# A change to a kernel

A Trainium2 kernel in raw Bass. Each change is traced through the code before it is run; then its result is given, and at the end why.

## The inputs

The reference program's inputs, by name, type and shape:

~~~text
L0_attn_x: float32 [16, 256, 128]
L0_attn_Wq: float32 [128, 1024]
L0_attn_bq: float32 [1024]
L0_attn_Wk: float32 [128, 1024]
L0_attn_bk: float32 [1024]
L0_attn_Wv: float32 [128, 1024]
L0_attn_bv: float32 [1024]
L0_attn_Wo: float32 [1024, 128]
L0_ffn_router_w: float32 [8, 128]
L0_ffn_router_b: float32 [8]
L0_ffn_gate_w: float32 [8, 512, 128]
L0_ffn_up_w: float32 [8, 512, 128]
L0_ffn_down_w: float32 [8, 128, 512]
L1_attn_w_dk: float32 [128, 128]
L1_attn_b_dk: float32 [128]
L1_attn_w_dv: float32 [128, 128]
L1_attn_b_dv: float32 [128]
L1_attn_w_uk: float32 [128, 128]
L1_attn_b_uk: float32 [128]
L1_attn_w_uv: float32 [128, 128]
L1_attn_b_uv: float32 [128]
L1_attn_w_o: float32 [128, 128]
L1_attn_b_o: float32 [128]
L1_ffn_router_w: float32 [128, 8]
L1_ffn_router_b: float32 [8]
L1_ffn_w1: float32 [8, 128, 256]
L1_ffn_b1: float32 [8, 256]
L1_ffn_w2: float32 [8, 256, 128]
L1_ffn_b2: float32 [8, 128]
L1_ffn_sw1: float32 [2, 128, 256]
L1_ffn_sb1: float32 [2, 256]
L1_ffn_sw2: float32 [2, 256, 128]
L1_ffn_sb2: float32 [2, 128]
~~~

## The kernel

This version passes the check below. Parts that the changes do not touch are left out, as marked.

~~~python
from contextlib import ExitStack
import concourse.bass as bass
from concourse import mybir
F32 = mybir.dt.float32
F32R = mybir.dt.float32r
BF16 = mybir.dt.bfloat16
I32 = mybir.dt.int32
U32 = mybir.dt.uint32
ALU = mybir.AluOpType
ACT = mybir.ActivationFunctionType
AX = mybir.AxisListType
P = 128
B, T = 16, 256
NT = B * T
QB = T // P
GT = 512
NG = NT // GT
GB = GT // P
# ... lines 19 to 22 left out
HP = H0 // 2
E0, F0 = 8, 512
FB0 = F0 // P
W0C = 2 * F0 + FB0 * P
# ... lines 27 to 32 left out
XW = P + 4
NB = 2 * NT // P + E0 - 1
STRIDE = NT + GT
IDLE = E0 * STRIDE
BR = 2 * P
XROWS = IDLE + E0 * BR
YROWS = 2 * NT + 2 * E0 * BR + 1
TAB = NB + 1
NB1 = 2 * NT // BR + E0 - 1
NTL = NT // P
RC = dict(iota=(0, E0), eoff=(8, E0), base=(16, E0), rb0=(24, E0), tri=(32, E0 * E0), thr=(96, NTL), jj=(128, TAB),
          tok=(128 + TAB, NTL), thr1=(128 + TAB + NTL, NT // BR))
RCW = 128 + TAB + NTL + NT // BR
class Counter:
    def __init__(self, eng, sem):
        self.eng, self.sem, self.base, self.per, self.k, self.i = eng, sem, 0, 0, 0, None
    def loop(self, i, per, first=0):
        assert self.i is None
        self.base, self.k, self.i, self.per = self.base + self.k - first * per, 0, i, per
        assert self.base >= 0, self.base
    def end(self, count):
        assert self.k == self.per, (self.k, self.per)
        self.base, self.k, self.i = self.base + self.per * count, 0, None
    def value(self):
        v = self.base + self.k
        return v if self.i is None else self.i * self.per + v
    def done(self, ins):
        self.k += 1
        ins.then_inc(self.sem, 1)
        self.eng.wait_ge(self.sem, self.value())
    def done_apart(self, ins, spare):
        self.done(ins)
        self.eng.memset(spare, 0.0)
# ... lines 66 to 69 left out
class Shared:
    pass
def attention0(nc, ctx, g, d):
    sb = lambda name, shape, dt=F32: ctx.enter_context(nc.sbuf_tensor("a0_" + name, shape, dt))
    g.sems = []
    def sem(name):
        g.sems.append(nc.alloc_semaphore("a0_" + name))
        return g.sems[-1]
# ... lines 78 to 82 left out
    wo = sb("wo", [P, HP, P])
# ... lines 84 to 87 left out
    xin = sb("xin", [P, QB, P])
    xres = sb("xres", [P, QB, P])
# ... lines 90 to 99 left out
    ot = sb("ot", [P, HP, T])
    w32 = ot[:].rearrange("p (a h) t -> p a (h t)", a=2)
    res = sb("res", [P, QB, P])
    stats = sb("stats", [P, QB, 6])
    mv = sb("mv", [P, QB, 2])
    veps = sb("veps", [P, QB])
    rstd = sb("rstd", [P, QB])
    halfs = sb("halfs", [P, QB])
    one = sb("one", [P, 1])
    nrm = sb("nrm", [P, QB, XW])
# ... lines 110 to 122 left out
    before = sb("before", [P, P], F32R)
# ... lines 124 to 126 left out
    QK = g.psum[:, 6, :]
    VO = g.psum[:, 7, :]
    loaded_c, loaded_w, x_in = sem("loaded_c"), sem("loaded_w"), sem("x_in")
    consts, w_split = sem("consts"), sem("w_split")
    xtr_ps, xt_act, xt_done = sem("xtr_ps"), sem("xt_act"), sem("xt_done")
    qk_ps, qk_done, v_ps, v_done = sem("qk_ps"), sem("qk_done"), sem("v_ps"), sem("v_done")
    sc_ps, nmx_done, exp_done, prob_done = sem("sc_ps"), sem("nmx_done"), sem("exp_done"), sem("prob_done")
    pt_ps, pt_done, pv_ps, ot_done = sem("pt_ps"), sem("pt_done"), sem("pv_ps"), sem("ot_done")
    y_ps, res_done, xres_done = sem("y_ps"), sem("res_done"), sem("xres_done")
    var_done, rstd_done, nrm_done = sem("var_done"), sem("rstd_done"), sem("nrm_done")
    ntr_ps, nt_act, nt_done = sem("ntr_ps"), sem("nt_act"), sem("nt_done")
# ... lines 138 to 145 stand in the diff
    CONSTS = 8
    SCATTERS = 2 * QB * 16
    rc = lambda name: g.rc[:, RC[name][0]:sum(RC[name])]
    x_d = d["x"].rearrange("b (q p) f -> b p q f", p=P)
    with nc.Block() as block:
        @block.sync
        def _(sp):
            sp.dma_start(xin[:], x_d[0]).then_inc(x_in, 16)
# ... lines 154 to 156 left out
            sp.dma_start(wo[:], d["wo"].rearrange("(h p) n -> p h n", p=P)).then_inc(loaded_c, 16)
            sp.dma_start(g.rc[:], d["rc"]).then_inc(loaded_c, 16)
            sp.dma_start(rw32[:], d["r0w"]).then_inc(loaded_c, 16)
            sp.dma_start(before32[:], d["before"]).then_inc(loaded_c, 16)
            sp.dma_start(g.xs[IDLE:XROWS].rearrange("(p r) f -> p (r f)", p=P), d["fill_idle"]).then_inc(zeroed, 16)
            def clear(c):
                for e in range(E0):
                    at = c * GT + e * STRIDE
                    rows = g.xs[bass.ds(at, GT)] if not isinstance(c, int) else g.xs[at:at + GT]
                    sp.dma_start(rows.rearrange("(p r) f -> p (r f)", p=P), d["fill"][e]).then_inc(zeroed, 16)
            clear(0)
            def loads(j, last=False):
                sp.wait_ge(zeroed, j * (E0 * 16) + (E0 + 1) * 16)
                clear(j + 1)
                for half in range(2):
                    i = j * 2 + half
# ... lines 173 to 182 stand in the diff
        @block.scalar
        def _(act):
            act.dma_start(g.ident[:], d["ident"]).then_inc(loaded_c, 16)
# ... lines 186 to 189 left out
            def activations():
                nc.scalar.activation(xt[:], QK[:, 0:T], ACT.Copy).then_inc(xt_act, 1)
                nc.scalar.activation(xt_h[:], QK[:, 0:T], ACT.Copy).then_inc(xt_act, 1)
            def exps(slot, h):
                for q in range(QB):
                    at = slice(0, P) if q == 0 else slice(P, SW)
                    last = nc.scalar.activation(prob[:, slot, h, at], S[:, 2 * slot + h, at], ACT.Exp,
                                                bias=nmx[:, slot, q, h:h + 1],
                                                accum_out=lsum[:, slot, h, q:q + 1])
                last.then_inc(exp_done, 1)
            act.wait_ge(xtr_ps, 1)
            activations()
            act.wait_ge(nmx_done, 1)
            exps(0, 0)
            exps(0, 1)
            act.sem_inc(ot_done, 1)
            def routed_columns(n):
                act.wait_ge(ntr_ps, n)
                nc.scalar.activation(xr_h[:], QK[:, 0:T], ACT.Copy).then_inc(nt_act, 1)
# ... lines 209 to 237 stand in the diff
        def _(pool):
            nc.gpsimd.memset(halfs[:], -0.5).then_inc(init, 1)
            nc.gpsimd.memset(one[:], 1.0).then_inc(init, 1)
            nc.gpsimd.memset(nrm[:], 0.0).then_inc(init, 1)
            pool.wait_ge(init, 3)
            pool.sem_inc(stage_free, 2)
            pool.sem_inc(kept, 1)
            pool.wait_ge(loaded_c, CONSTS * 16)
            nc.gpsimd.tensor_copy(g.cum[:, QB * 2, :], rc("base")).then_inc(pool_cum, 1)
            def residual_input(i, first):
                pool.wait_ge(x_in, i * 16 + 16)
                if not first:
                    pool.wait_ge(res_done, i)
                nc.gpsimd.tensor_tensor(xres[:], xin[:], one[:].unsqueeze(2).to_broadcast([P, QB, P]), ALU.mult
                                        ).then_inc(xres_done, 1)
# ... lines 253 to 274 left out
            def running_counts(n):
# ... lines 276 to 279 left out
                pool.wait_ge(oh_done, n)
                for k in range(QB * 2):
                    pool.wait_ge(pool_cum, chain + 1 + k)
                    nc.gpsimd.tensor_tensor(g.cum[:, k + 1, :], g.cum[:, k, :].bitcast(F32), oh[:, k, :].bitcast(F32),
                                            ALU.add).then_inc(pool_cum, 1)
                pool.wait_ge(pool_cum, chain + 1 + QB * 2)
                pool.sem_inc(cum_done, 1)
            def scatter_rows(n, q):
                for k in (2 * q, 2 * q + 1):
                    nc.gpsimd.indirect_dma_start(g.xs, bass.IndirectOffsetOnAxis(ap=idx[:, k:k + 1], axis=0),
                                                 nrm[:, q, :], None).then_inc(scattered, 16)
            def scale(slot, n):
                pool.wait_ge(rl_done, n)
                for q, at in enumerate((slice(0, P), slice(P, SW))):
                    last = nc.gpsimd.tensor_tensor(prob[:, slot, 0, at], prob[:, slot, 0, at],
                                                   rl[:, slot, 0, q:q + 1].to_broadcast(prob[:, slot, 0, at].shape), ALU.mult)
# ... lines 296 to 306 stand in the diff
                        residual_input(i, first)
                    if hp == 2 and not first:
                        keep_rows(i)
                    if hp == 3:
                        weights_high(i, half, j)
                    if hp == 4:
                        weights_low(i, half)
                    if hp == 5 and not first:
                        running_counts(i)
                    if hp == 7 and not first:
                        pool.wait_ge(zeroed, (j + half) * (E0 * 16) + 16)
                        pool.wait_ge(idx_done, i)
                        pool.sem_inc(may_scatter, 1)
                        pool.wait_ge(named, i)
                        pool.sem_inc(may_scatter, 1)
                        scatter_rows(i, 0)
# ... lines 323 to 331 stand in the diff
            running_counts(B)
            pool.wait_ge(zeroed, (B // 2 + 1) * (E0 * 16) + 16)
            pool.wait_ge(idx_done, B)
# ... lines 335 to 339 left out
        def _(dve):
# ... lines 341 to 354 left out
            def evac_qk(hp, n):
                dve.wait_ge(qk_ps, n)
                nc.vector.tensor_scalar(qkt[:, hp % 2, 0, :], QK[:, 0:T], bias[:, 0, hp % HP:hp % HP + 1], SCALE, ALU.add, ALU.mult)
                nc.vector.tensor_scalar(qkt[:, hp % 2, 1, :], QK[:, T:2 * T], bias[:, 1, hp % HP:hp % HP + 1], None, ALU.add
                                        ).then_inc(qk_done, 1)
            def evac_v(hp, n):
                dve.wait_ge(v_ps, n)
                nc.vector.tensor_copy(v[:, hp % 4], VO[:, 0:QB * P].rearrange("p (q n) -> p q n", q=QB)
                                      ).then_inc(v_done, 1)
            def maxima(slot, n):
                dve.wait_ge(sc_ps, n)
                nc.vector.reduce_max(nmx[:, slot, 0, :], S[:, 2 * slot:2 * slot + 2, 0:P], AX.X, negate=True)
                nc.vector.reduce_max(nmx[:, slot, 1, :], S[:, 2 * slot:2 * slot + 2, P:SW], AX.X, negate=True).then_inc(nmx_done, 1)
            def normalise(slot, h, n):
                dve.wait_ge(exp_done, n)
                if h == 0:
                    nc.vector.reciprocal(rl[:, slot, h, :], lsum[:, slot, h, :]).then_inc(rl_done, 1)
                    return
                chain.done(nc.vector.reciprocal(rl[:, slot, h, :], lsum[:, slot, h, :]))
                nc.vector.tensor_scalar(prob[:, slot, h, 0:P], prob[:, slot, h, 0:P], rl[:, slot, h, 0:1], None, ALU.mult)
                nc.vector.tensor_scalar(prob[:, slot, h, P:SW], prob[:, slot, h, P:SW], rl[:, slot, h, 1:2], None,
                                        ALU.mult).then_inc(prob_done, 1)
            def residual(n):
                dve.wait_ge(y_ps, n)
                dve.wait_ge(xres_done, n)
# ... lines 380 to 397 stand in the diff
                dve.wait_ge(nt_act, n)
                nc.vector.tensor_tensor(xr_l[:], QK[:, 0:T], xr_h[:].bitcast(F32), ALU.subtract).then_inc(nt_done, 1)
            def logits(n):
                dve.wait_ge(lg_ps, n)
                chain.done_apart(nc.vector.tensor_tensor(lt[:], QK[:, 0:QB * E0].rearrange("p (q e) -> p q e", q=QB),
                                                         rc("rb0").unsqueeze(1).to_broadcast([P, QB, E0]), ALU.add), g.spare[:])
                dve.sem_inc(lg_done, 1)
# ... lines 405 to 411 left out
            def choices(n):
                nc.vector.tensor_tensor(g.gap[:, bass.ds(n * QB - QB, QB)], top[:, :, 0], top[:, :, 1], ALU.subtract)
                nc.vector.tensor_copy(nrm[:, :, P + 1], topi[:, :, 0])
                chain.done(nc.vector.tensor_copy(topf[:], topi[:, :, 0:2]))
                nc.vector.tensor_tensor(oh[:], rc("iota").unsqueeze(1).to_broadcast([P, QB * 2, E0]),
                                        topf[:].rearrange("p q k -> p (q k)").unsqueeze(2).to_broadcast([P, QB * 2, E0]),
                                        ALU.is_equal).then_inc(oh_done, 1)
            def slots(n):
                dve.wait_ge(rk_done, n)
# ... lines 421 to 426 stand in the diff
            evac_qk(1, 2)
            evac_v(1, 2)
            maxima(0, 1)
            evac_qk(2, 3)
            evac_v(2, 3)
# ... lines 432 to 442 stand in the diff
                        logits(i)
                    if hp == 4 and not first:
# ... lines 445 to 475 stand in the diff
                for q in range(QB):
                    last = nc.tensor.transpose(QK[:, q * P:(q + 1) * P], src[:, q, 0:P], g.ident[:])
                last.then_inc(signal, 1)
            def project_qk(hp):
                hp = hp % HP
# ... lines 481 to 491 left out
            def scores(slot, hp):
                heads = [(S[:, 2 * slot + h, :], qkt[h * DK0:(h + 1) * DK0, hp % 2, 0, :],
                          qkt[h * DK0:(h + 1) * DK0, hp % 2, 1, :]) for h in range(2)]
                for out, q, k in heads:
                    nc.tensor.matmul(out[:, 0:P], q[:, 0:P], k[:, 0:P], start=True, stop=True)
                for out, q, k in heads:
                    nc.tensor.matmul(out[:, P:SW], q[:, P:T], k, start=True, stop=False)
                for out, q, k in heads:
                    last = nc.tensor.matmul(out[:, 2 * P:SW], identb[:], mask[:], start=False, stop=True)
                last.then_inc(sc_ps, 1)
            def output(n, signal):
                pe.wait_ge(ot_done, n)
                for q in range(QB):
                    for hp in range(HP):
                        last = nc.tensor.matmul(QK[:, q * P:(q + 1) * P], ot[:, hp, q * P:(q + 1) * P], wo[:, hp, :],
                                                start=hp == 0, stop=hp == HP - 1)
                last.then_inc(signal, 1)
# ... lines 509 to 513 left out
            def ranks(n):
# ... lines 515 to 518 left out
                nc.tensor.matmul(out, g.ones[:], g.cum[:, 0:QB * 2, :].rearrange("p g e -> p (g e)"), start=False, stop=True
                                 ).then_inc(rank_ps, 1)
            pe.wait_ge(loaded_c, CONSTS * 16)
            pe.wait_ge(x_in, 16)
# ... lines 523 to 528 left out
            for s in range(2):
                pe.wait_ge(qk_done, s + 1)
                pe.wait_ge(v_done, s + 1)
# ... lines 532 to 538 stand in the diff
                    pe.wait_ge(prob_done, s + 1)
                    for h in range(2):
                        for t in range(3):
# ... lines 542 to 549 stand in the diff
                    if hp == 3 and not first:
# ... lines 551 to 562 stand in the diff
                        at = slice(h * DK0, (h + 1) * DK0)
                        nc.tensor.matmul(out[:, 0:T], v[:, hp % 4, 0, at], probt[:, hp % 2, h, 0:T], start=True, stop=False)
                    for h in range(2):
                        out = VO[h * DK0:(h + 1) * DK0, :]
# ... lines 567 to 573 left out
                        pe.wait_ge(nt_done, i)
                    if hp == 3 and not first:
# ... lines 576 to 611 stand in the diff
    act_out, hid = sb("act_out", [P, 2, F]), sb("hid", [P, 2, F])
    hid_h, hid_l = sb("hid_h", [P, 2, F], F32R), sb("hid_l", [P, 2, F], F32R)
    y_low = sb("y_low", [P, P])
# ... lines 615 to 621 stand in the diff
        "ht_ps", "hh_done", "hl_done", "down_ps", "low_done", "y_done"))
    x_in = [sem(f"x_in{k}") for k in range(SLOTS)]
# ... lines 624 to 634 left out
    def after(eng, signal, n):
        if not isinstance(n, int) or n > 0:
            eng.wait_ge(signal, n)
    with nc.Block() as block:
        @block.sync
        def _(sp):
            def load(j, u):
                at = in_at[0:1, bass.ds(j, 1)] if not isinstance(j, int) else in_at[0:1, j:j + 1]
# ... lines 643 to 649 stand in the diff
                for u in range(SLOTS):
                    sp.wait_ge(y_out[u], i * 16)
                    load(i * SLOTS + u, u)
            for j in range(NB // SLOTS * SLOTS, NB):
# ... lines 654 to 656 left out
        def _(pool):
            def scatter(j, u):
                pool.wait_ge(y_done, j + 1)
                pool.sem_inc(may_scatter, 1)
# ... lines 661 to 670 left out
        def _(pe):
# ... lines 672 to 702 left out
            def turn_input(j, u, turn):
                pe.wait_ge(x_in[u], turn)
                after(pe, xl_done, j)
                nc.tensor.transpose(XT[:, 0:P], xrow[:, u, 0:P], g.ident[:]).then_inc(xt_ps, 1)
            def step(j, u, turn, looped):
                if looped or 0 <= j < NB:
                    gate_up(j, u)
                if looped or 0 <= j - 1 < NB:
                    turn_hidden(j - 1, (u - 1) % SLOTS)
                if looped or 0 <= j - 2 < NB:
# ... lines 713 to 720 stand in the diff
                for u in range(SLOTS):
                    step(i * SLOTS + u, u, (i + (u + 2) // SLOTS) * 16 + 16, True)
            for j in range(BLOCKS_LOOPED.stop, NB + 2):
                step(j, j % SLOTS, ((j + 2) // SLOTS + 1) * 16, False)
        @block.scalar
        def _(act):
# ... lines 727 to 734 left out
            def rest(j):
                act.wait_ge(down_ps, j + 1)
                after(act, y_done, j)
                nc.scalar.activation(y_low[:], Y[:, P:2 * P], ACT.Copy).then_inc(low_done, 1)
# ... lines 739 to 742 left out
            def step(j, u, looped):
                if looped or 0 <= j < NB:
                    gate(j, u)
                if looped or 0 <= j - 1 < NB:
                    hidden_high(j - 1, u - 1)
                if looped or 0 <= j - 2 < NB:
                    rest(j - 2)
                if looped or j + 2 < NB:
                    input_high(j + 2, u)
# ... lines 752 to 783 stand in the diff
                after(dve, ht_ps, j - 1)
                nc.vector.tensor_tensor(hid[:, u % 2, :], act_out[:, u % 2, :], U[:, u % 2, :], ALU.mult).then_inc(prod_done, 1)
            def hidden_low(j, u):
                dve.wait_ge(hh_done, j + 1)
                nc.vector.tensor_tensor(hid_l[:, u % 2, :], HT[:, u % 2, :], hid_h[:, u % 2, :].bitcast(F32), ALU.subtract
                                        ).then_inc(hl_done, 1)
            def output(j, u):
                dve.wait_ge(low_done, j + 1)
                nc.vector.tensor_tensor(yrow[:, u, :], Y[:, 0:P], y_low[:], ALU.add).then_inc(y_done, 1)
# ... lines 793 to 799 left out
            def step(j, u, looped):
                if looped or 0 <= j < NB:
                    product(j, u)
                if looped or 0 <= j - 1 < NB:
                    hidden_low(j - 1, u - 1)
                if looped or 0 <= j - 2 < NB:
# ... lines 806 to 812 stand in the diff
    sem = lambda name: ctx.enter_context(nc.semaphore("m1_" + name))
    rc = lambda name: g.rc[:, RC[name][0]:sum(RC[name])]
    XSLOTS, YSLOTS = 6, 4
    N = NB1
    expert, w_at, in_at = g.expert, g.w_at, g.in_at
# ... lines 818 to 822 left out
    G, HT, Y, XT = g.psum[:, 0:2, :], g.psum[:, 2:4, :], g.psum[:, 4:6, 0:BR], g.psum[:, 6:8, 0:BR]
    xt_ps, x_done, gate_ps, act_done, ht_ps, ht_done, down_ps, y_done, dest_done = (sem(n) for n in (
        "xt_ps", "x_done", "gate_ps", "act_done", "ht_ps", "ht_done", "down_ps", "y_done", "dest_done"))
    x_in = [sem(f"x_in{k}") for k in range(XSLOTS)]
# ... lines 827 to 831 left out
    with nc.Block() as block:
# ... lines 833 to 913 left out
        def _(dve):
# ... lines 915 to 918 left out
            def output(j):
                dve.wait_ge(down_ps, j + 1)
                after(dve, y_out[j % YSLOTS], j // YSLOTS * 32)
                nc.vector.tensor_copy(yrow[:, j % YSLOTS].rearrange("p h n -> p (h n)"), Y[:, j % 2, :]).then_inc(y_done, 1)
# ... lines 923 to 935 left out
def attention1(nc, ctx, g, d):
    sb = lambda name, shape, dt=F32: ctx.enter_context(nc.sbuf_tensor("a1_" + name, shape, dt))
    g.sems = []
    def sem(name):
        g.sems.append(nc.alloc_semaphore("a1_" + name))
        return g.sems[-1]
# ... lines 942 to 975 left out
    ot = sb("ot", [P, T])
    rt = sb("rt", [P, T])
    stats, mv = sb("stats", [P, QB, 6]), sb("mv", [P, QB, 2])
    veps, rstd, halfs = sb("veps", [P, QB]), sb("rstd", [P, QB]), sb("halfs", [P, QB])
    one = sb("one", [P, 1])
    nrm = sb("nrm", [P, 2, QB, XW])
# ... lines 982 to 985 left out
    ysum, res = sb("ysum", [P, QB, P]), sb("res", [P, QB, P])
    cstats, cmv = sb("cstats", [P, QB, 6]), sb("cmv", [P, QB, 2])
    cveps, crstd = sb("cveps", [P, QB]), sb("crstd", [P, QB])
    rows = sb("rows", [P, QB, P])
# ... lines 990 to 997 left out
    before32, before = sb("before32", [P, P]), sb("before", [P, P], F32R)
# ... lines 999 to 1009 left out
    TB = NB1 + 1
    count, more = sb("count", [P, E1]), sb("more", [P, E1, NT // BR])
    blocks, below, upto = sb("blocks", [P, E1]), sb("below", [P, E1, E1]), sb("upto", [P, E1])
    skip, start = sb("skip", [P, E1]), sb("start", [P, E1])
    done, at_start = sb("done", [P, TB, E1]), sb("at_start", [P, TB])
    idle, row = sb("idle", [P, TB]), sb("row", [P, TB])
# ... lines 1016 to 1019 left out
    loaded, consts, dve_chain, pool_chain = sem("loaded"), sem("consts"), sem("dve_chain"), sem("pool_chain")
    sel_in, sel_done = sem("sel_in"), sem("sel_done")
    lat_ps, lat_done, k_ps, k_done, v_ps, v_done, turn_ps = (sem(n) for n in (
        "lat_ps", "lat_done", "k_ps", "k_done", "v_ps", "v_done", "turn_ps"))
    xsin_done, ksin_done, xcos_done, kcos_done, q_split, k_split = (sem(n) for n in (
        "xsin_done", "ksin_done", "xcos_done", "kcos_done", "q_split", "k_split"))
    stack_ps, stack_act, stack_dve, s1_ps, mx_done, nmx_done, mt_ps, mt_done = (sem(n) for n in (
        "stack_ps", "stack_act", "stack_dve", "s1_ps", "mx_done", "nmx_done", "mt_ps", "mt_done"))
    st_ps, exp_done, pv_ps, osb_done = (sem(n) for n in ("st_ps", "exp_done", "pv_ps", "osb_done"))
    o_ps, o_done, ot_ps, ot_done, y_ps, rt_done, rows_ps, var_done, rstd_done, nrm_done, ntr_ps, nt_act, nt_done = (
        sem(n) for n in ("o_ps", "o_done", "ot_ps", "ot_done", "y_ps", "rt_done", "rows_ps", "var_done", "rstd_done",
                         "nrm_done", "ntr_ps", "nt_act", "nt_done"))
# ... lines 1032 to 1035 left out
    lg_ps, lg_done, lt_ps, lt_done, oh_done, cum_done, rank_ps, rk_done, idx_done = (sem(n) for n in (
        "lg_ps", "lg_done", "lt_ps", "lt_done", "oh_done", "cum_done", "rank_ps", "rk_done", "idx_done"))
# ... lines 1038 to 1042 left out
    count_ps, table, biases, rows_in, zero_rows = (sem(n) for n in ("count_ps", "table", "biases", "rows_in", "zero_rows"))
# ... lines 1044 to 1047 left out
    rc = lambda name: g.rc[:, RC[name][0]:sum(RC[name])]
# ... lines 1049 to 1143 left out
            def maxima(n):
                pe.wait_ge(nmx_done, n)
                for q in range(QB):
                    last = nc.tensor.transpose(R1[0:2 * H1, q * P:(q + 1) * P], mh[:, q, :].bitcast(F32), g.ident[:])
                last.then_inc(mt_ps, 1)
            def scores(t, p):
                for h in (2 * t, 2 * t + 1):
                    out = ST[:, 2 * (t % 2) + h % 2, :]
                    nc.tensor.matmul(out.rearrange("p (k q) -> p k q", k=QB), pick[:, h:h + 1].to_broadcast([P, P]),
                                     mt[:, p].unsqueeze(1).to_broadcast([P, QB, T]), start=True, stop=False)
                    for k in range(QB):
                        last = nc.tensor.matmul(out[:, k * T:(k + 1) * T], k_stk[:, p, h // HG, k * P:(k + 1) * P], q_stk[:, p, h, :],
                                                start=False, stop=k == QB - 1)
                last.then_inc(st_ps, 1)
# ... lines 1158 to 1456 left out
            def exps(t, n):
                act.wait_ge(st_ps, n * NPR + t + 1)
                k = t // 2
                nc.scalar.activation(prob[:, k % 2, 2 * (t % 2):2 * (t % 2) + 2, :], ST[:, 2 * (t % 2):2 * (t % 2) + 2, :],
                                     ACT.Exp, scale=SCALE).then_inc(exp_done, 1)
# ... lines 1462 to 1730 left out
            def maxima(h, bank, n):
                dve.wait_ge(s1_ps, n * H1 + (h + 1 - H1))
                nc.vector.reduce_max(mx[:, :, h:h + 1], bank.rearrange("p (q k) -> p q k", q=QB), AX.X).then_inc(mx_done, 1)
# ... lines 1734 to 1753 left out
            def variances(n):
                dve.wait_ge(rows_ps, n)
                for q in range(QB):
                    last = nc.vector.bn_stats(stats[:, q, :], MISC[:, q * P:(q + 1) * P])
                chain.done_apart(last, g.spare[:])
                for q in range(QB):
                    last = nc.vector.bn_aggr(mv[:, q, :], stats[:, q:q + 1, :])
                chain.done(last)
                nc.vector.tensor_scalar(veps[:], mv[:, :, 1], EPS, None, ALU.add).then_inc(var_done, 1)
            def normalise(p, n):
                dve.wait_ge(rstd_done, n)
                for q in range(QB):
                    last = nc.vector.tensor_scalar(nrm[:, p, q, 0:P], MISC[:, q * P:(q + 1) * P], mv[:, q, 0:1], rstd[:, q:q + 1],
                                                   ALU.subtract, ALU.mult)
                last.then_inc(nrm_done, 1)
# ... lines 1769 to 1799 left out
                nc.vector.tensor_tensor(oh[:], rc("iota").unsqueeze(1).to_broadcast([P, QB * 2, E1]),
                                        topf[:].rearrange("p q k -> p (q k)").unsqueeze(2).to_broadcast([P, QB * 2, E1]),
                                        ALU.is_equal).then_inc(oh_done, 1)
# ... lines 1803 to 1949 left out
                chain.done(nc.vector.tensor_tensor(count[:], R0[:, 0:E1], rc("eoff"), ALU.subtract))
# ... lines 1951 to 1959 left out
                nc.vector.scalar_tensor_tensor(start[:], skip[:], float(BR), rc("eoff"), ALU.mult, ALU.add)
# ... lines 1961 to 1964 left out
                chain.done(nc.vector.tensor_tensor(done[:], wide(rc("iota")), g.expert[:].unsqueeze(2).to_broadcast([P, TB, E1]),
                                                   ALU.is_equal))
# ... lines 1967 to 2012 left out
def final1(nc, ctx, g, d):
    sb = lambda name, shape, dt=F32: ctx.enter_context(nc.sbuf_tensor("f1_" + name, shape, dt))
    sem = lambda name: ctx.enter_context(nc.semaphore("f1_" + name))
    SLOTS = 4
    th, pr = sb("th", [P, NTL]), sb("pr", [P, 2, NTL])
    yin = sb("yin", [P, SLOTS, GB, 2, P])
    part, res = sb("part", [P, GB, P]), sb("res", [P, 2, GB, P])
    stats, mv = sb("stats", [P, GB, 6]), sb("mv", [P, 2, GB, 2])
    veps, rstd, halfs = sb("veps", [P, GB]), sb("rstd", [P, 2, GB]), sb("halfs", [P, GB])
    shift = sb("shift", [P, 2, GB])
    out = sb("out", [P, 2, GB, P])
    th_done, consts, dve_chain, var_done, rstd_done, res_done, shift_done, out_done = (sem(n) for n in (
# ... lines 2025 to 2027 left out
    with nc.Block() as block:
# ... lines 2029 to 2053 left out
        def _(act):
            nc.scalar.activation(th[:], g.gap[:], ACT.Tanh, scale=0.5).then_inc(th_done, 1)
            for n in range(NG):
# ... lines 2057 to 2059 left out
                for b in range(GB):
                    last = nc.scalar.activation(out[:, n % 2, b, :], res[:, n % 2, b, :], ACT.Identity,
                                                scale=rstd[:, n % 2, b:b + 1], bias=shift[:, n % 2, b:b + 1])
                last.then_inc(out_done, 1)
        @block.vector
        def _(dve):
            chain = Counter(dve, dve_chain)
            def residual(n):
                dve.wait_ge(y_in[n % SLOTS], (n // SLOTS + 1) * 16)
                for b in range(GB):
                    k = n * GB + b
                    last = nc.vector.scalar_tensor_tensor(part[:, b, :], yin[:, n % SLOTS, b, 0, :], pr[:, 0, k:k + 1],
                                                          g.x1[:, k * P:(k + 1) * P], ALU.mult, ALU.add)
                chain.done(last)
                if n >= 2:
                    dve.wait_ge(out_done, n - 1)
                for b in range(GB):
                    k = n * GB + b
                    last = nc.vector.scalar_tensor_tensor(res[:, n % 2, b, :], yin[:, n % SLOTS, b, 1, :], pr[:, 1, k:k + 1],
                                                          part[:, b, :], ALU.mult, ALU.add)
                chain.done(last)
                dve.sem_inc(res_done, 1)
                for b in range(GB):
                    last = nc.vector.bn_stats(stats[:, b, :], res[:, n % 2, b, :])
                chain.done_apart(last, g.spare[:])
                for b in range(GB):
                    last = nc.vector.bn_aggr(mv[:, n % 2, b, :], stats[:, b:b + 1, :])
                chain.done(last)
                if n >= 1:
                    dve.wait_ge(rstd_done, n)
                nc.vector.tensor_scalar(veps[:], mv[:, n % 2, :, 1], EPS, None, ALU.add).then_inc(var_done, 1)
# ... lines 2091 to 2103 left out
def layout(inputs):
# ... lines 2105 to 2117 left out
    idle = np.zeros((E0 * BR, XW), np.float32)
# ... lines 2119 to 2125 left out
    half = DH1 // 2
# ... lines 2127 to 2168 left out
def program(nc, d):
    with ExitStack() as ctx:
        g = Shared()
        keep = lambda name, shape, dt=F32: ctx.enter_context(nc.sbuf_tensor(name, shape, dt))
        g.psum = ctx.enter_context(nc.psum_tensor("psum", [P, 8, 512], F32))
        g.spare = keep("spare", [P, 1])
        g.ident = keep("ident", [P, P])
        g.ones = keep("ones", [P, P], F32R)
        g.rc = keep("rc", [P, RCW])
        g.cum = keep("cum", [P, QB * 2 + 1, E0], F32R)
        g.gap = keep("gap", [P, NTL])
        g.x1 = keep("x1", [P, NT])
        xs = [nc.dram_tensor(f"xs{k}", (XROWS, XW), F32).ap() for k in range(2)]
        yt = [nc.dram_tensor(f"yt{k}", (YROWS, P), F32).ap() for k in range(2)]
# ... lines 2183 to 2188 stand in the diff
            nc.all_engine_barrier()
            with ExitStack() as a:
# ... lines 2191 to 2196 left out
        g.expert, g.w_at, g.in_at = keep("expert", [P, NB1 + 1]), keep("w_at", [P, NB1 + 1], I32), keep("in_at", [P, NB1 + 1], I32)
# ... lines 2198 to 2219 left out
~~~

## The check

Each version is built for the chip and then run in the instruction-level simulator with its race detector on. The run must end, and the outputs must be finite and agree with the reference within bounds. A version can fail by a data race, a semaphore race, a deadlock, NaN or inf, wrong values, a read of memory that it has not written, or a refusal by the build. The simulator fills memory that was never written with NaN and refuses most reads of bytes that still belong to an earlier tile.

## Change 1, to the kernel above

~~~diff
--- before.py
+++ after.py
@@ -138,8 +138,8 @@
     init, dve_chain, pool_chain = sem("init"), sem("dve_chain"), sem("pool_chain")
     stage_in = [sem("stage_in0"), sem("stage_in1")]
     stage_free = sem("stage_free")
-    lg_ps, lg_done, oh_done, cum_done, rank_ps, rk_done, idx_done = (sem(n) for n in (
-        "lg_ps", "lg_done", "oh_done", "cum_done", "rank_ps", "rk_done", "idx_done"))
+    lg_ps, lg_done, oh_done, cum_done, rank_ps, rk_done, idx_done, count_ps = (sem(n) for n in (
+        "lg_ps", "lg_done", "oh_done", "cum_done", "rank_ps", "rk_done", "idx_done", "count_ps"))
     zeroed, scattered, kept, pool_cum = sem("zeroed"), sem("scattered"), sem("kept"), sem("pool_cum")
     may_scatter, named = sem("may_scatter"), sem("named")
     rl_done, scaled = sem("rl_done"), sem("scaled")
@@ -173,10 +173,11 @@
                     sp.wait_ge(stage_free, i + 1)
                     sp.dma_start(stage[:, half, :], d["w0"][:, bass.ds(i * (W0C // 2), W0C // 2)]
                                  ).then_inc(stage_in[half], 16)
+                    if last and half:
+                        continue
                     sp.wait_ge(xres_done, i + 1)
                     sp.wait_ge(xtr_ps, i + 1)
-                    nxt = 0 if last and half else i + 1
-                    sp.dma_start(xin[:], x_d[bass.ds(nxt, 1)].rearrange("a p q f -> p (a q) f")).then_inc(x_in, 16)
+                    sp.dma_start(xin[:], x_d[bass.ds(i + 1, 1)].rearrange("a p q f -> p (a q) f")).then_inc(x_in, 16)
             with sp.Fori(0, B // 2 - 1) as j:
                 loads(j)
             loads(B // 2 - 1, last=True)
@@ -209,29 +210,33 @@
             def routed_ranks(n):
                 act.wait_ge(rank_ps, n)
                 nc.scalar.activation(rk[:], QK[:, 0:QB * 2 * E0].rearrange("p (g e) -> p g e", e=E0), ACT.Copy).then_inc(rk_done, 1)
-            def batch(i, first):
+            def batch(i, first, final=False):
                 for hp in range(HP):
                     s = i * HP + hp
-                    act.wait_ge(nmx_done, s + 2)
-                    exps((hp + 1) % 2, 0)
+                    more = not final or hp + 1 < HP
+                    if more:
+                        act.wait_ge(nmx_done, s + 2)
+                        exps((hp + 1) % 2, 0)
                     act.wait_ge(pt_ps, s + 1)
                     nc.scalar.activation(probt[:, hp % 2], PT[:, :, 0:SW], ACT.Copy).then_inc(pt_done, 1)
                     if hp == 2 and not first:
                         routed_columns(i)
-                    if hp == 5:
+                    if hp == 5 and not final:
                         act.wait_ge(xtr_ps, i + 2)
                         activations()
                     if hp == 6 and not first:
                         routed_ranks(i)
-                    exps((hp + 1) % 2, 1)
+                    if more:
+                        exps((hp + 1) % 2, 1)
                     if hp == 0 and not first:
                         act.wait_ge(y_ps, i)
                     act.wait_ge(pv_ps, s + 1)
                     nc.scalar.activation(ot[:, hp, :], VO[:, 0:T], ACT.Identity,
                                          bias=bias[:, 2, hp:hp + 1]).then_inc(ot_done, 1)
             batch(0, True)
-            with act.Fori(1, B) as i:
+            with act.Fori(1, B - 1) as i:
                 batch(i, False)
+            batch(B - 1, False, True)
             routed_columns(B)
             routed_ranks(B)
         @block.gpsimd
@@ -296,11 +301,13 @@
                 last.then_inc(scaled, 1)
             def batch(j, half):
                 i = j * 2 + half
-                first, second = isinstance(j, int) and half == 0, isinstance(j, int) and half == 1
+                whole = isinstance(j, int)
+                first, second, last = whole and i == 0, whole and i == 1, whole and i == B - 1
                 for hp in range(HP):
                     if hp == 1 and not first:
                         power(i)
-                    scale((hp + 1) % 2, i * HP + hp + 2)
+                    if not last or hp + 1 < HP:
+                        scale((hp + 1) % 2, i * HP + hp + 2)
                     if hp == 0 and not (first or second):
                         scatter_rows(i - 1, 1)
                     if hp == 1:
@@ -323,9 +330,11 @@
             scale(0, 1)
             batch(0, 0)
             batch(0, 1)
-            with pool.Fori(1, B // 2) as j:
+            with pool.Fori(1, B // 2 - 1) as j:
                 batch(j, 0)
                 batch(j, 1)
+            batch(B // 2 - 1, 0)
+            batch(B // 2 - 1, 1)
             scatter_rows(B - 1, 1)
             power(B)
             keep_rows(B)
@@ -380,18 +389,20 @@
                 chain.done(nc.vector.tensor_tensor(res[:], QK[:, 0:QB * P].rearrange("p (q n) -> p q n", q=QB), xres[:],
                                                    ALU.add))
                 dve.sem_inc(res_done, 1)
-                for q in range(QB):
-                    last = nc.vector.bn_stats(stats[:, q, :], res[:, q, :])
+                variances(res)
+            def variances(rows):
+                for q in range(QB):
+                    last = nc.vector.bn_stats(stats[:, q, :], rows[:, q, :])
                 chain.done_apart(last, g.spare[:])
                 for q in range(QB):
                     last = nc.vector.bn_aggr(mv[:, q, :], stats[:, q:q + 1, :])
                 chain.done(last)
                 nc.vector.tensor_scalar(veps[:], mv[:, :, 1], EPS, None, ALU.add).then_inc(var_done, 1)
-            def layernorm(n):
+            def layernorm(n, rows=res):
                 dve.wait_ge(rstd_done, n)
                 dve.wait_ge(kept, n)
                 for q in range(QB):
-                    last = nc.vector.tensor_scalar(nrm[:, q, 0:P], res[:, q, :], mv[:, q, 0:1], rstd[:, q:q + 1],
+                    last = nc.vector.tensor_scalar(nrm[:, q, 0:P], rows[:, q, :], mv[:, q, 0:1], rstd[:, q:q + 1],
                                                    ALU.subtract, ALU.mult)
                 last.then_inc(nrm_done, 1)
             def routed_columns(n):
@@ -421,6 +432,31 @@
                 chain.done(nc.vector.tensor_tensor(ohr[:], oh[:].bitcast(F32), rk[:], ALU.mult))
                 chain.done(nc.vector.reduce_sum(slot[:], ohr[:], AX.X))
                 nc.vector.tensor_copy(idx[:], slot[:]).then_inc(idx_done, 1)
+            def tables():
+                t = g.t0
+                wide = lambda a: a.unsqueeze(1).to_broadcast([P, TAB, E0])
+                dve.wait_ge(count_ps, 1)
+                chain.done(nc.vector.tensor_tensor(t.count[:], VO[:, 0:E0], rc("eoff"), ALU.subtract))
+                chain.done(nc.vector.tensor_tensor(t.more[:], t.count[:].unsqueeze(2).to_broadcast([P, E0, NT // P]),
+                                                   rc("thr").unsqueeze(1).to_broadcast([P, E0, NT // P]), ALU.is_gt))
+                chain.done(nc.vector.reduce_sum(t.blocks[:], t.more[:], AX.X))
+                chain.done(nc.vector.tensor_tensor(t.below[:], t.blocks[:].unsqueeze(1).to_broadcast([P, E0, E0]),
+                                                   rc("tri").rearrange("p (a b) -> p a b", a=E0), ALU.mult))
+                chain.done(nc.vector.reduce_sum(t.upto[:], t.below[:], AX.X))
+                nc.vector.tensor_tensor(t.skip[:], t.blocks[:], t.upto[:], ALU.subtract)
+                chain.done(nc.vector.tensor_tensor(t.done[:], wide(t.upto[:]), rc("jj").unsqueeze(2).to_broadcast([P, TAB, E0]),
+                                                   ALU.is_le))
+                nc.vector.scalar_tensor_tensor(t.start[:], t.skip[:], float(P), rc("eoff"), ALU.mult, ALU.add)
+                chain.done(nc.vector.reduce_sum(t.expert[:], t.done[:], AX.X))
+                nc.vector.tensor_scalar(t.idle[:], t.expert[:], float(E0) - 0.5, float(IDLE - (NB - E0 + 1) * P), ALU.is_gt, ALU.mult)
+                nc.vector.tensor_scalar(t.w_at[:], t.expert[:], float(E0 - 1), float(W0C), ALU.min, ALU.mult)
+                chain.done(nc.vector.tensor_tensor(t.done[:], wide(rc("iota")), t.expert[:].unsqueeze(2).to_broadcast([P, TAB, E0]),
+                                                   ALU.is_equal))
+                chain.done(nc.vector.tensor_tensor(t.done[:], t.done[:], wide(t.start[:]), ALU.mult))
+                chain.done(nc.vector.reduce_sum(t.at_start[:], t.done[:], AX.X))
+                chain.done(nc.vector.scalar_tensor_tensor(t.row[:], rc("jj"), float(P), t.at_start[:], ALU.mult, ALU.add))
+                chain.done(nc.vector.tensor_tensor(t.row[:], t.row[:], t.idle[:], ALU.add))
+                chain.done(nc.vector.tensor_scalar(t.in_at[:], t.row[:], float(XROWS - P), None, ALU.min))
             activations(2)
             evac_qk(0, 1)
             evac_v(0, 1)
@@ -432,11 +468,14 @@
             maxima(1, 2)
             normalise(0, 0, 1)
             normalise(0, 1, 2)
-            def batch(i, first):
+            def batch(i, first, final=False):
                 for hp in range(HP):
                     s = i * HP + hp
-                    normalise((hp + 1) % 2, 0, s * 2 + 3)
-                    maxima(hp % 2, s + 3)
+                    more = not final or hp + 1 < HP
+                    if more:
+                        normalise((hp + 1) % 2, 0, s * 2 + 3)
+                    if not final or hp + 2 < HP:
+                        maxima(hp % 2, s + 3)
                     if hp == 2 and not first:
                         routed_columns(i)
                     if hp == 3 and not first:
@@ -445,31 +484,37 @@
                         top_two()
                     if hp == 5 and not first:
                         choices(i)
-                    if hp == 5:
+                    if hp == 5 and not final:
                         activations(i * 2 + 4)
                     if hp == 7 and not first:
                         slots(i)
-                    normalise((hp + 1) % 2, 1, s * 2 + 4)
+                    if more:
+                        normalise((hp + 1) % 2, 1, s * 2 + 4)
                     if hp == 0 and not first:
                         residual(i)
                     if hp == 1 and not first:
                         layernorm(i)
-                    evac_qk(hp + 3, s + 4)
-                    evac_v(hp + 3, s + 4)
+                    if not final or hp + 3 < HP:
+                        evac_qk(hp + 3, s + 4)
+                        evac_v(hp + 3, s + 4)
             batch(0, True)
             dve.sem_inc(dve_chain, LOOPED)
             chain.k += LOOPED
-            with dve.Fori(1, B) as i:
+            with dve.Fori(1, B - 1) as i:
                 chain.loop(i, LOOPED, 1)
                 batch(i, False)
-            chain.end(B)
-            residual(B)
-            layernorm(B)
+            chain.end(B - 1)
+            batch(B - 1, False, True)
+            sums = QK[:, 0:QB * P].rearrange("p (q n) -> p q n", q=QB)
+            dve.wait_ge(y_ps, B)
+            variances(sums)
+            layernorm(B, sums)
             routed_columns(B)
             logits(B)
             top_two()
             choices(B)
             slots(B)
+            tables()
         @block.tensor
         def _(pe):
             def rows_to_columns(src, signal):
@@ -532,7 +577,13 @@
                 project_qk(s + 1)
                 project_v(s + 1)
                 scores(s, s)
-            def batch(i, first):
+            def output_pairs(first, last):
+                for hp in range(first, last):
+                    for q in range(QB):
+                        end = nc.tensor.matmul(QK[:, q * P:(q + 1) * P], ot[:, hp, q * P:(q + 1) * P], wo[:, hp, :],
+                                               start=False, stop=hp == HP - 1 and q == QB - 1)
+                return end
+            def batch(i, first, final=False):
                 for hp in range(HP):
                     s = i * HP + hp
                     pe.wait_ge(scaled, s + 1)
@@ -542,8 +593,9 @@
                             last = nc.tensor.transpose(PT[:, h, t * P:(t + 1) * P],
                                                        prob[:, hp % 2, h, t * P:(t + 1) * P], g.ident[:])
                     last.then_inc(pt_ps, 1)
-                    pe.wait_ge(qk_done, s + 3)
-                    scores(hp % 2, hp + 2)
+                    if not final or hp + 2 < HP:
+                        pe.wait_ge(qk_done, s + 3)
+                        scores(hp % 2, hp + 2)
                     if hp == 2 and not first:
                         pe.wait_ge(nrm_done, i)
                         rows_to_columns(nrm, ntr_ps)
@@ -551,12 +603,15 @@
                         router(i)
                     if hp == 6 and not first:
                         ranks(i)
-                    if hp == 5:
+                    if hp == 5 and not final:
                         pe.wait_ge(x_in, i * 16 + 32)
                         rows_to_columns(xin, xtr_ps)
                     if hp == 0 and not first:
                         output(i * HP + 1, y_ps)
-                    pe.wait_ge(v_done, s + 3)
+                    if not final or hp + 2 < HP:
+                        pe.wait_ge(v_done, s + 3)
+                    else:
+                        pe.wait_ge(ot_done, s + 1)
                     pe.wait_ge(pt_done, s + 1)
                     for h in range(2):
                         out = VO[h * DK0:(h + 1) * DK0, :]
@@ -576,36 +631,40 @@
                         pe.wait_ge(lg_done, i)
                     if hp == 6 and not first:
                         pe.wait_ge(rk_done, i)
+                    if final and hp == 6:
+                        pe.wait_ge(xres_done, B)
+                        pe.wait_ge(ot_done, s + 1)
+                        nc.tensor.matmul(QK[:, 0:QB * P], g.ident[:], xres[:].rearrange("p q n -> p (q n)"), start=True, stop=False)
+                        output_pairs(0, 6)
+                    if final and hp == 7:
+                        output_pairs(6, 7)
+                    if final and hp + 3 >= HP:
+                        continue
                     if hp == 5:
                         pe.wait_ge(xt_done, i + 2)
                     project_qk(hp + 3)
                     pe.wait_ge(ot_done, s + 2)
                     project_v(hp + 3)
             batch(0, True)
-            with pe.Fori(1, B) as i:
+            with pe.Fori(1, B - 1) as i:
                 batch(i, False)
-            pe.wait_ge(qk_done, B * HP + 3)
-            output(B * HP + 1, y_ps)
+            batch(B - 1, False, True)
+            pe.wait_ge(ot_done, B * HP + 1)
+            output_pairs(HP - 1, HP).then_inc(y_ps, 1)
             pe.wait_ge(nrm_done, B)
             rows_to_columns(nrm, ntr_ps)
             pe.wait_ge(nt_done, B)
             router(B)
             pe.wait_ge(lg_done, B)
             ranks(B)
+            nc.tensor.matmul(VO[:, 0:E0], g.ones[:], g.cum[:, QB * 2, :], start=True, stop=True).then_inc(count_ps, 1)
 def routed0(nc, ctx, g, d):
     sb = lambda name, shape, dt=F32: ctx.enter_context(nc.sbuf_tensor("m0_" + name, shape, dt))
     sem = lambda name: ctx.enter_context(nc.semaphore("m0_" + name))
-    rc = lambda name: g.rc[:, RC[name][0]:sum(RC[name])]
     SLOTS = 8
     F, FB, WC, DN = F0, FB0, W0C, 2 * F0
     BLOCKS_LOOPED = range(SLOTS, NB - 2 - (NB - 2) % SLOTS)
-    count, more = sb("count", [P, E0]), sb("more", [P, E0, NT // P])
-    blocks, below, upto = sb("blocks", [P, E0]), sb("below", [P, E0, E0]), sb("upto", [P, E0])
-    skip, start = sb("skip", [P, E0]), sb("start", [P, E0])
-    done = sb("done", [P, TAB, E0])
-    expert, at_start = sb("expert", [P, TAB]), sb("at_start", [P, TAB])
-    idle, row = sb("idle", [P, TAB]), sb("row", [P, TAB])
-    w_at, in_at = sb("w_at", [P, TAB], I32), sb("in_at", [P, TAB], I32)
+    expert, w_at, in_at = g.t0.expert, g.t0.w_at, g.t0.in_at
     xrow = sb("xrow", [P, SLOTS, XW])
     dest = sb("dest", [P, SLOTS], U32)
     x_h, x_l = sb("x_h", [P, 2, P], F32R), sb("x_l", [P, 2, P], F32R)
@@ -615,7 +674,6 @@
     yrow = sb("yrow", [P, SLOTS, P])
     G, U, HT = g.psum[:, 0:2, 0:F], g.psum[:, 2:4, :], g.psum[:, 4:6, 0:F]
     Y, XT = g.psum[:, 6, :], g.psum[:, 7, :]
-    count_ps, table, dve_chain = sem("count_ps"), sem("table"), sem("dve_chain")
     xt_ps, xh_done, xl_done, gate_ps, up_ps, act_done, prod_done = (sem(n) for n in (
         "xt_ps", "xh_done", "xl_done", "gate_ps", "up_ps", "act_done", "prod_done"))
     ht_ps, hh_done, hl_done, down_ps, low_done, y_done = (sem(n) for n in (
@@ -643,7 +701,6 @@
                 row = nc.values_load(at, engines=(mybir.EngineType.SP,), min_val=0, max_val=XROWS - P,
                                      skip_runtime_bounds_check_because="the table's rows are clamped")
                 sp.dma_start(xrow[:, u, :], g.xs[bass.ds(row, P)]).then_inc(x_in[u], 16)
-            sp.wait_ge(table, 1)
             for j in range(SLOTS):
                 load(j, j)
             with sp.Fori(1, NB // SLOTS) as i:
@@ -713,8 +770,6 @@
                     down(j - 2, (u - 2) % SLOTS)
                 if looped or j + 2 < NB:
                     turn_input(j + 2, (u + 2) % SLOTS, turn)
-            nc.tensor.matmul(Y[:, 0:E0], g.ones[:], g.cum[:, QB * 2, :], start=True, stop=True).then_inc(count_ps, 1)
-            pe.wait_ge(table, 1)
             for j in range(-2, BLOCKS_LOOPED.start):
                 step(j, j % SLOTS, ((j + 2) // SLOTS + 1) * 16, False)
             with pe.Fori(BLOCKS_LOOPED.start // SLOTS, BLOCKS_LOOPED.stop // SLOTS) as i:
@@ -752,32 +807,6 @@
             steps(act, step)
         @block.vector
         def _(dve):
-            chain = Counter(dve, dve_chain)
-            def tables():
-                wide = lambda a: a.unsqueeze(1).to_broadcast([P, TAB, E0])
-                dve.wait_ge(count_ps, 1)
-                chain.done(nc.vector.tensor_tensor(count[:], Y[:, 0:E0], rc("eoff"), ALU.subtract))
-                chain.done(nc.vector.tensor_tensor(more[:], count[:].unsqueeze(2).to_broadcast([P, E0, NT // P]),
-                                                   rc("thr").unsqueeze(1).to_broadcast([P, E0, NT // P]), ALU.is_gt))
-                chain.done(nc.vector.reduce_sum(blocks[:], more[:], AX.X))
-                chain.done(nc.vector.tensor_tensor(below[:], blocks[:].unsqueeze(1).to_broadcast([P, E0, E0]),
-                                                   rc("tri").rearrange("p (a b) -> p a b", a=E0), ALU.mult))
-                chain.done(nc.vector.reduce_sum(upto[:], below[:], AX.X))
-                nc.vector.tensor_tensor(skip[:], blocks[:], upto[:], ALU.subtract)
-                chain.done(nc.vector.tensor_tensor(done[:], wide(upto[:]), rc("jj").unsqueeze(2).to_broadcast([P, TAB, E0]),
-                                                   ALU.is_le))
-                nc.vector.scalar_tensor_tensor(start[:], skip[:], float(P), rc("eoff"), ALU.mult, ALU.add)
-                chain.done(nc.vector.reduce_sum(expert[:], done[:], AX.X))
-                nc.vector.tensor_scalar(idle[:], expert[:], float(E0) - 0.5, float(IDLE - (NB - E0 + 1) * P), ALU.is_gt, ALU.mult)
-                nc.vector.tensor_scalar(w_at[:], expert[:], float(E0 - 1), float(WC), ALU.min, ALU.mult)
-                chain.done(nc.vector.tensor_tensor(done[:], wide(rc("iota")), expert[:].unsqueeze(2).to_broadcast([P, TAB, E0]),
-                                                   ALU.is_equal))
-                chain.done(nc.vector.tensor_tensor(done[:], done[:], wide(start[:]), ALU.mult))
-                chain.done(nc.vector.reduce_sum(at_start[:], done[:], AX.X))
-                chain.done(nc.vector.scalar_tensor_tensor(row[:], rc("jj"), float(P), at_start[:], ALU.mult, ALU.add))
-                chain.done(nc.vector.tensor_tensor(row[:], row[:], idle[:], ALU.add))
-                chain.done(nc.vector.tensor_scalar(in_at[:], row[:], float(XROWS - P), None, ALU.min))
-                dve.sem_inc(table, 1)
             def product(j, u):
                 dve.wait_ge(act_done, j + 1)
                 dve.wait_ge(up_ps, j + 1)
@@ -806,7 +835,6 @@
                     output(j - 2, (u - 2) % SLOTS)
                 if looped or j + 2 < NB:
                     input_low(j + 2, (u + 2) % SLOTS)
-            tables()
             steps(dve, step)
 def routed1(nc, ctx, g, d):
     sb = lambda name, shape, dt=F32: ctx.enter_context(nc.sbuf_tensor("m1_" + name, shape, dt))
@@ -2183,6 +2211,15 @@
         g.xs, g.yt = xs[0], yt[0]
         with ExitStack() as c:
             g.w = c.enter_context(nc.sbuf_tensor("w0", [P, 2, E0 * W0C], F32R))
+            table = lambda name, shape, dt=F32: c.enter_context(nc.sbuf_tensor("t0_" + name, shape, dt))
+            g.t0 = t = Shared()
+            t.count, t.more = table("count", [P, E0]), table("more", [P, E0, NT // P])
+            t.blocks, t.below, t.upto = table("blocks", [P, E0]), table("below", [P, E0, E0]), table("upto", [P, E0])
+            t.skip, t.start = table("skip", [P, E0]), table("start", [P, E0])
+            t.done = table("done", [P, TAB, E0])
+            t.expert, t.at_start = table("expert", [P, TAB]), table("at_start", [P, TAB])
+            t.idle, t.row = table("idle", [P, TAB]), table("row", [P, TAB])
+            t.w_at, t.in_at = table("w_at", [P, TAB], I32), table("in_at", [P, TAB], I32)
             with ExitStack() as a:
                 attention0(nc, a, g, d)
             nc.clear_and_free_semaphores(g.sems)
~~~

### Trace

1. The hunks in order.
 - Semaphores: `count_ps` joins attention0's list.
 - SP: the last half-batch skips the dummy `xin` reload and its waits.
 - ACT: `batch` gains `final`, the loop becomes 1..B-2, and batch B-1 is peeled.
 - Pool: the last `scale` is dropped, and j=7 is peeled.
 - DVE: `variances(rows)` is split out, and `layernorm` gets a row source. `tables()` moves here and reads `VO`. Batch B-1 is peeled, and the last layernorm reads `QK` (bank 6).
 - PE: `output_pairs` is added, `xres` is added through `g.ident` into bank 6, new `ot_done` waits appear, and the counts matmul goes to `VO` (bank 7).
 - routed0: the table tiles, `count_ps`, `table`, `dve_chain`, `rc` and `tables` go away.
 - program: the `g.t0` tiles are allocated next to `g.w`.

2. SP and `x_in`. `loads(7, last=True)` covers i=14 and i=15. At i=14 it loads `xin` for batch 15 after `xres_done` 15 and `xtr_ps` 15. At i=15, `continue` ends the half. `x_in` ends at 16*16=256. Pool's `residual_input(15)` waits 15*16+16=256. PE's `x_in` wait of i*16+32 is guarded by `not final`; at i=14 it is 256. No remaining printed wait needs 272.

3. Can a peeled wait lack its increment? HP is 8, since hp==7 is used and pairs run (0,6),(6,7),(HP-1,HP). For i=15, s runs 120..127.
 - PE makes scores for hp≤5, so `sc_ps` reaches 128. DVE's `maxima` runs for hp≤5 with s+3≤128.
 - ACT waits `nmx_done` s+2 for hp≤6, at most 128.
 - `normalise` waits s*2+3 and s*2+4 for hp≤6, at most 256 = 2*128 `exp_done`.
 - `scale` waits `rl_done` s+2≤128, and PE waits `scaled` and `prob_done` s+1≤128.
 The four sides cut at the same pairs.

4. Projection tail. PE projects hp+3 for hp≤4, and DVE evacuates under `hp + 3 < HP`, the same set. At hp=5 PE waits `qk_done` 125+3=128, which is `evac_qk(7, 124+4)`. This also proves bank 6 free before `ranks(15)` at hp=6. The skipped `xt_done` wait stands after `continue`, so at hp=5 it is never met. `v_done` at hp=5 is 128, the evacuation of pair 7.

5. Bank 7 at hp=6 and 7. There `v_done` is replaced by `pe.wait_ge(ot_done, s + 1)`. ACT starts with `act.sem_inc(ot_done, 1)`, so pair number s is complete at s+2, and s+1 means pair s-1 has left `VO`. At hp=6 that is ACT's read of pair 5, the last occupant, since no `project_v` came between. Hp=7 is alike. No bank conflict with ACT follows.

6. The open accumulation in bank 6. At hp=6 PE issues `ranks(15)`, then PV, then waits `rk_done` 15. ACT has copied the ranks by then, and its `routed_ranks` precedes its wait on `pv_ps`, so no cycle arises. Next come `xres_done` 16 and `ot_done` 127, that is pairs up to 5 (125+2=127). The identity matmul covers columns 0:256 with start=True, and `output_pairs` adds with start=False. Does another start=True fall in bank 6 before the end? At hp=7 PE does transposes to `PT` and PV to `VO`; `QK` is declared as bank 6 and `VO` as bank 7, while `PT`'s bank line is left out. ACT already read `PT` in the same period as `QK` holds live results, and `PT[:, h, ...]` spans its own banks. The Trainium skill (PSUM page) clears bits only over the bank written, so the group's bits stand.

7. Pairs 6 and 7. At hp=7, `ot_done` 128 covers pair 6 (126+2) before `output_pairs(6, 7)`. Then `ot_done` B*HP+1=129 covers pair 7. The last matmul has stop=True and increments `y_ps`: 15 from hp=0 plus this one make 16, as `dve.wait_ge(y_ps, B)` asks. `end` is bound in every call.

8. Is `xres` batch 15's data? Pool writes it after `res_done` 15, which `residual(15)` increments at hp=0 of batch 15, and `xres_done` becomes 16. There is no later write. The final `res_done` increment disappears; the only printed waiter uses i≤15. The matmul computes ident.T @ xres with N=256 and K=128, both F32 as are `ot` and `wo`: legal, one bank, and equal to the identity times the rows.

9. Final layernorm. `variances(sums)` reads bank 6 after `y_ps` 16, and `tensor_scalar` reads it again; each has one PSUM tensor input, which the Trainium skill (PSUM page) allows. PE next writes bank 6 after `nrm_done` B, attached to the last such read. `var_done` still rises once for `power(B)`. Could `keep_rows(B)` read `res`, now stale? Its body is left out, but `residual` overwrites `res` with no wait on `kept`, whereas `layernorm` waits `kept` before writing `nrm`; the protocol guards `nrm`, not `res`.

10. Counter. Let K0 be the total before the loop. `loop` sets the base to K0-per, and `end(B - 1)` gives K0+(B-2)*per, matching 14 trips for i=1..14. Old `end(B)` matched 15. The peeled batch then uses plain integers. In the loops i runs 1..14 on ACT, PE and DVE; Pool's j runs 1..6 and then 7.

11. Pool flags. `first` is now `whole and i == 0`, so j=7 still does power, scatter, counts and `scatter_rows(i - 1, 1)`. The new `last` in `batch` is separate from the local one in `scale`. `pool.wait_ge(zeroed, (j + half) * ...)` reaches 8*128+16 at most, below SP's clears. Bodies of `weights_high` and `weights_low` are left out; they already accept int j from batch 0.

12. Counts matmul. It follows `ranks(B)`. Pool increments `cum_done` only after `pool_cum` shows all four adds, so `g.cum[:, 4, :]` is complete. The wait in `ranks` is in left-out lines; `ranks` itself reads cum rows written by that chain. `VO`'s last reader was ACT's pair 7, covered by `ot_done` 129. DVE reads `VO` after `count_ps` 1. The rk copy by ACT is in another bank.

13. `tables()`. Every read of a fresh result is preceded by a `chain.done` on that result or a later instruction, in the old order. `skip` is issued before the done-mask whose completion is awaited, then `start` reads it; the same holds for `start`, `idle` and `w_at`. `WC` became `W0C`, the same value. `rc` tables arrive in the one `g.rc` load that earlier router steps already use. `at_start` and `row` are written before being read.

14. Removed `table` waits. SP's and PE's readers now sit in routed0, after `nc.all_engine_barrier()`. DVE's last `chain.done` waited for `in_at`, behind `w_at` on the same strict FIFO. `expert, w_at, in_at = g.t0...` binds the names. Whether left-out routed0 lines still use `rc` or `table` is not visible. The tiles live in context `c`, outside `a`, so leaving attention0 does not free them.

15. Space. TAB=72: `done` 2304 bytes, `more` 1024, six rows of 288 make 1728, `below` 256, five small tiles 160: 5472 bytes newly alive during attention0. The attention0 total cannot be formed from the printed lines.

16. Weighing. No fault is established. The riskiest access is the long accumulation in bank 6, closed by `rk_done` before its start=True and by `nrm_done` before the next transpose. The remaining risks are attention0's SBUF room and a stale name in unseen routed0 lines. The forecast is that the version passes.

Verdict before the run: it passes the check (chance of passing: 85 in 100).

### Result

The version passed the check. It also gave the right result on a Trainium2 chip.

## Why change 1 passed

A near version deadlocked:

~~~text
DeadlockException: Deadlock detected!
simulate(): machine quiescent with 52 timeline(s) still parked — deadlock:
  core 0 I-1157: parked on SemWait { wait: SyncWait { sync_type: semaphore, id: 106, ant_name: Some("a0_xt_act"), wait_mode: sem_ge_imm, wait_value: Some(4), wait_reg: None }, receive_overhead_ns: 7 }
  core 0 I-163: parked on SemWait { wait: SyncWait { sync_type: semaphore, id: 122, ant_name: Some("a0_xres_done"), wait_mode: sem_ge_reg, wait_value: None, wait_reg: Some("SP_tmp_154") }, receive_overhead_ns: 0 }
[cut]
~~~

From that version to this one (the hunks that bear on the fault; 5 others are left out):

~~~diff
--- before.py
+++ after.py
@@ -584,5 +584,5 @@
                                                start=False, stop=hp == HP - 1 and q == QB - 1)
                 return end
-            def batch(i, first, last=False):
+            def batch(i, first, final=False):
                 for hp in range(HP):
                     s = i * HP + hp
@@ -594,5 +594,5 @@
                                                        prob[:, hp % 2, h, t * P:(t + 1) * P], g.ident[:])
                     last.then_inc(pt_ps, 1)
-                    if not last or hp + 2 < HP:
+                    if not final or hp + 2 < HP:
                         pe.wait_ge(qk_done, s + 3)
                         scores(hp % 2, hp + 2)
@@ -604,10 +604,10 @@
                     if hp == 6 and not first:
                         ranks(i)
-                    if hp == 5 and not last:
+                    if hp == 5 and not final:
                         pe.wait_ge(x_in, i * 16 + 32)
                         rows_to_columns(xin, xtr_ps)
                     if hp == 0 and not first:
                         output(i * HP + 1, y_ps)
-                    if not last or hp + 2 < HP:
+                    if not final or hp + 2 < HP:
                         pe.wait_ge(v_done, s + 3)
                     else:
@@ -632,12 +632,12 @@
                     if hp == 6 and not first:
                         pe.wait_ge(rk_done, i)
-                    if last and hp == 6:
+                    if final and hp == 6:
                         pe.wait_ge(xres_done, B)
                         pe.wait_ge(ot_done, s + 1)
                         nc.tensor.matmul(QK[:, 0:QB * P], g.ident[:], xres[:].rearrange("p q n -> p (q n)"), start=True, stop=False)
                         output_pairs(0, 6)
-                    if last and hp == 7:
+                    if final and hp == 7:
                         output_pairs(6, 7)
-                    if last and hp + 3 >= HP:
+                    if final and hp + 3 >= HP:
                         continue
                     if hp == 5:
~~~

The schedule holds because the peel flag keeps its value through all eight pairs of a batch. In PE's `batch`, the transposes assign `last = nc.tensor.transpose(PT[...` just before `last.then_inc(pt_ps, 1)`. The flag is named `final`, so `if hp == 5 and not final:` still sees False for batches 0 to 14.

The near version named the parameter `last`. From the first transpose on it held an instruction, which Python most likely takes as true. `if hp == 5 and not last:` then failed in batch 0, and the `rows_to_columns(xin, xtr_ps)` inside `batch` was never emitted. The branches meant for the last batch were taken in batch 0 too: `continue` skipped the projections from hp 5 on, and hp 6 met `pe.wait_ge(xres_done, B)`.

The message fits. ACT waits `xtr_ps` for `i + 2` = 2, so its second pair of `xt_act` increments never comes. DVE's `activations(4)` is likely the parked wait on `a0_xt_act` for 4. SP's wait on `a0_xres_done` likely follows, as Pool stalls. The deciding rule is Python name binding, read from the code. ACT's and DVE's `batch` do not assign `last` in their printed lines, so a flag of that name would look harmless there; their hunks of this repair are not printed.

With the flag intact, the long group in bank 6 starts after `pe.wait_ge(rk_done, i)` and ends in the `y_ps` increment. DVE's reads precede the next transpose through `nrm_done`. The result on the chip was right as well.

The trace in hindsight. The forecast was right. Steps 3 to 7 decided it: the cuts agree on all engines, and `ot_done` 127, 128 and 129 recount correctly against the initial `sem_inc`. Step 11 checked the flag name against a local `last` only for Pool; for PE, where `last` really is assigned inside `batch`, no step asked, though `final` was relied on throughout. Step 3 inferred HP as 8, since `HP = H0 // 2` is printed but the line that sets `H0` is left out. Step 6 placed `PT` outside bank 6 without its declaration, step 9 guessed at `keep_rows`, and step 12 rested on the unseen wait in `ranks`. The result settles those doubts, the stale-name doubt of step 14 and the room doubt of step 15, where 5472 bytes recounts correctly.

To carry over. When a build-time flag parameter is added to a function that emits instructions, check that no assignment in that body reuses its name before a later test; a helper's own local of that name is harmless.
